# A change to a kernel

A Trainium2 kernel in raw Bass. Each change is traced through the code before it is run; then its result is given, and at the end why.

## The inputs

From the reference program:

~~~python
kernel_name = 'mk_gnn_resnorm_d4_gnn_r8_7c959f'
~~~

The reference program's inputs, by name, type and shape:

~~~text
x: float32 [6250, 128]
src: int32 [106250]
dst: int32 [106250]
edge_attr_128: float32 [106250, 128]
edge_attr_50: float32 [106250, 50]
edge_weight: float32 [106250]
edge_weight_n2: float32 [106250]
L0_gnn_W: float32 [128, 128]
L0_gnn_a: float32 [1, 256]
L1_gnn_W0: float32 [128, 128]
L1_gnn_W1: float32 [128, 128]
L2_gnn_Wq: float32 [128, 128]
L2_gnn_bq: float32 [128]
L2_gnn_Wk: float32 [128, 128]
L2_gnn_bk: float32 [128]
L2_gnn_Wv: float32 [128, 128]
L2_gnn_bv: float32 [128]
L2_gnn_We: float32 [128, 8]
L2_gnn_be: float32 [8]
L2_gnn_Wo: float32 [128, 128]
L2_gnn_bo: float32 [128]
L3_gnn_fw1: float32 [50, 128]
L3_gnn_fb1: float32 [128]
L3_gnn_fw2: float32 [128, 128]
L3_gnn_fb2: float32 [128]
L3_gnn_aw1: float32 [128, 128]
L3_gnn_ab1: float32 [128]
L3_gnn_aw2: float32 [128, 128]
L3_gnn_ab2: float32 [128]
L3_gnn_ow1: float32 [128, 128]
L3_gnn_ob1: float32 [128]
L3_gnn_ow2: float32 [128, 128]
L3_gnn_ob2: float32 [128]
~~~

## The kernel

This version passes the check below. Parts that the changes do not touch are left out, as marked.

~~~python
import concourse.bass as bass
from concourse import mybir
from contextlib import ExitStack, contextmanager
P = 128
D = 128
N = 6250
E = 106250
NG = 50
NH, HD = 8, 16
NB = -(-N // P)
NN = NB * P
CH = 8
NC = 832
EP = P * NC
CHUNKS = NC // CH
FULLC = E // P
REST = E - P * FULLC
SLOTS = 4
PW = 64
SW = 16
W0 = 132
W2 = 144
KVW = D + NH * (HD + 1)
BIG = 1e30
GB = 7
GROUPS = NB // GB
F32, BF16, I32 = mybir.dt.float32, mybir.dt.bfloat16, mybir.dt.int32
# ... lines 28 to 31 left out
def semaphores(nc):
    held = []
    def sem(name):
        held.append(nc.alloc_semaphore(name=name))
        return held[-1]
    yield sem
# ... lines 38 to 50 left out
def again(eng, sem, i, unit):
    if not (isinstance(i, int) and i == 0):
        eng.wait_ge(sem, i * unit)
# ... lines 54 to 57 left out
def gnn(nc, t, out):
    top = ExitStack()
    with top:
        def keep(name, shape, dt=F32):
            return top.enter_context(nc.sbuf_tensor(name, shape, dt))
        def dram(name, shape):
            return nc.dram_tensor(name, shape, F32, kind="Internal").ap()
# ... lines 65 to 72 left out
        base = [keep(f"base{k}", [P, NB]) for k in range(2)]
        count = [keep(f"count{k}", [P, NB]) for k in range(2)]
        has = [keep(f"has{k}", [P, NB]) for k in range(2)]
        endi = [keep(f"endi{k}", [P, NB + 2 * GB], I32) for k in range(2)]
        carryi = [keep(f"carryi{k}", [P, 1], I32) for k in range(2)]
        goes = [keep(f"goes{k}", [P, P]) for k in range(2)]
        goesT = [keep(f"goesT{k}", [P, P]) for k in range(2)]
# ... lines 80 to 86 stand in the diff
        NS = NC + 2 * CH
        src_d = keep("src_d", [P, NS], I32)
        meta_d = keep("meta_d", [P, NS, 5])
        dst_s = keep("dst_s", [P, NS], I32)
        src_s = keep("src_s", [P, NS], I32)
        meta_s = keep("meta_s", [P, NS, 2 + NH])
# ... lines 93 to 97 left out
        fw1 = keep("fw1", [P, D])
        fw2, aw1, aw2, ow1, ow2 = (keep(n, [P, D]) for n in ("fw2", "aw1", "aw2", "ow1", "ow2"))
        fb1, ab1, ob1 = (keep(n, [P, 1]) for n in ("fb1", "ab1", "ob1"))
        fb2, ab2, ob2 = (keep(n, [P, D]) for n in ("fb2", "ab2", "ob2"))
        T0, T1, TQ = dram("T0", (NN, W0)), dram("T1", (NN, D)), dram("TQ", (NN, D))
        TH, T3, TKV = dram("TH", (NN, D)), dram("T3", (NN, D)), dram("TKV", (NN, KVW))
# ... lines 104 to 109 stand in the diff
                col_i = ctx.enter_context(nc.sbuf_tensor("col_i", [P, P], I32))
                part_i = ctx.enter_context(nc.sbuf_tensor("part_i", [P, 1], I32))
                colf = ctx.enter_context(nc.sbuf_tensor("colf", [P, P], F32))
                raw = ctx.enter_context(nc.sbuf_tensor("raw", [P, 3, D], F32))
                acol = ctx.enter_context(nc.sbuf_tensor("acol", [P, 2], F32))
                keys = [ctx.enter_context(nc.sbuf_tensor(f"keys{k}", [P, NC], I32)) for k in range(2)]
                cut = ctx.enter_context(nc.sbuf_tensor("cut", [P, NC], I32))
# ... lines 117 to 125 left out
                iotas, cleared, loaded, consts, wT, risen_all, a01 = (
                    sem(n)
# ... lines 128 to 156 left out
                def _(sp):
                    sp.wait_ge(cleared, 13)
                    for to, of in loads:
                        sp.dma_start(to, of).then_inc(loaded, 16)
                @block.gpsimd
                def _(pool):
                    nc.gpsimd.iota(col_i[:, :], pattern=[[1, P]], base=0, channel_multiplier=0).then_inc(iotas, 1)
                    nc.gpsimd.iota(part_i[:, :], pattern=[[0, 1]], base=0, channel_multiplier=1).then_inc(iotas, 1)
# ... lines 165 to 229 left out
                def _(pe):
                    pe.wait_ge(consts, 1)
                    pe.wait_ge(loaded, 16 * len(loads))
                    for k in range(3):
                        m = nc.tensor.transpose(psT[:, k, :], raw[:, k, :], ident[:, :])
                    m.then_inc(wT, 1)
                    pe.wait_ge(risen_all, 1)
                    nc.tensor.matmul(psF[:, :], risen[:, :], ones[:, 0:1], start=True, stop=True)
                    nc.tensor.matmul(psA[:, :], raw[:, 0, :], acol[:, :], start=True, stop=True).then_inc(a01, 1)
        def attr_loads(sp, source, width, dst, slots, free, unit, ready, rest):
            view = source[0:P * FULLC].rearrange("(p c) f -> p c f", p=P)
            def step(i, h):
                again(sp, free[h], i, unit)
                sp.dma_start(dst(h), view[:, bass.ds((i * slots + h) * CH, CH), :]).then_inc(ready[h], 16)
# ... lines 244 to 253 left out
        def count_edges(inkeys):
            inputs, hi, lo, scores = inkeys
            with semaphores(nc) as sem, ExitStack() as ctx:
# ... lines 257 to 265 left out
                s = {n: sem(n) for n in (
                    "ea_rest", "hot", "counted", "flipped",
                    "eaT_ready", "scored", "score_kept", "zb_ready", "all_counted", "between", "total")}
                ea_ready = [sem(f"ea_ready{h}") for h in range(4)]
                ea_free = [sem(f"ea_free{h}") for h in range(4)]
                block = ctx.enter_context(nc.Block())
                @block.sync
                def _(sp):
                    attr_loads(sp, t["edge_attr_128"], D, lambda h: ea[:, h], 4, ea_free, 1, ea_ready, s["ea_rest"])
                @block.vector
                def _(dve):
# ... lines 277 to 288 left out
                    def score(i, h):
                        k0 = i * 2 + h
                        dve.wait_ge(s["scored"], k0 + 1)
                        v.tensor_tensor(scores[:, bass.ds(k0 * CH, CH), 2:2 + NH], psS[h][:, :, :],
                                        over(be[:, :], CH), ALU.add).then_inc(s["score_kept"], 1)
# ... lines 294 to 314 left out
                def _(act):
                    def step(i, h):
                        k0 = i * 4 + h
                        if not (isinstance(k0, int) and k0 < 2):
                            act.wait_ge(s["scored"], k0 - 1)
                        act.wait_ge(s["flipped"], k0 + 1)
                        nc.scalar.copy(eaT[:, h % 2, :], psE[h % 2][:, :]).then_inc(s["eaT_ready"], 1)
                        act.sem_inc(ea_free[h], 1)
                    each(act, CHUNKS, 4, step)
# ... lines 324 to 365 left out
        def sort_edges(inkeys, order):
            inputs, hi, lo, scores = inkeys
            k, tag = order, "ds"[order]
            rw, table = ((PW, sorted_d), (SW, sorted_s))[k]
            fields, nfield = ((inputs, 4), (scores, 2 + NH))[k]
            SL = 4
            with semaphores(nc) as sem, ExitStack() as ctx:
                def sb(n, shape, dt=F32):
                    return ctx.enter_context(nc.sbuf_tensor(f"so{tag}_{n}", shape, dt))
# ... lines 375 to 378 left out
                run = sb("run", [P, CH, NB])
# ... lines 380 to 388 left out
                s = {n: sem(f"so{tag}_{n}") for n in (
                    "cleared", "rest", "hot", "flipped", "BT", "alike", "masked", "added", "run", "ranked",
                    "placed", "fields", "go")}
                sent = [sem(f"so{tag}_sent{h}") for h in range(SL)]
                attrs = [sem(f"so{tag}_attrs{h}") for h in range(SL)] if k == 0 else None
                block = ctx.enter_context(nc.Block())
                def since(eng, sem_, i, h, back):
                    if not (isinstance(i, int) and i * SL + h < back):
                        eng.wait_ge(sem_, i * SL + h + 1 - back)
# ... lines 398 to 401 left out
                    def _(sp):
                        sp.wait_ge(s["cleared"], 1)
                        attr_loads(sp, t["edge_attr_50"], NG, lambda h: rec[:, h, :, 4:4 + NG], SL,
                                   sent, 16 * CH, attrs, s["rest"])
                @block.gpsimd
                def _(pool):
                    def step(i, h):
                        pool.wait_ge(s["placed"], i * SL + h + 1)
                        if k == 0:
                            pool.wait_ge(attrs[h], 16 * (i + 1))
                        pool.wait_ge(s["fields"], i * SL + h + 1)
                        pool.sem_inc(s["go"], 1)
                        for j in range(CH):
                            nc.gpsimd.indirect_dma_start(
                                out=table[:, :], out_offset=bass.IndirectOffsetOnAxis(ap=pos[:, h, j:j + 1], axis=0),
                                in_=rec[:, h, j, :], in_offset=None).then_inc(sent[h], 16)
                    each(pool, CHUNKS, SL, step)
                    for h in range(SL):
                        pool.wait_ge(sent[h], 16 * CH * (CHUNKS // SL))
                @block.vector
                def _(dve):
                    v = nc.vector
                    v.memset(rec[:, :, :, :], 0.0).then_inc(s["cleared"], 1)
                    def hot(i, h):
# ... lines 426 to 429 left out
                        v.tensor_tensor(B[:, h], over(iota[:, :], CH),
                                        along(lo[k][:, bass.ds(k0 * CH, CH)], P), ALU.is_equal).then_inc(s["hot"], 1)
                    def mask(i, h):
                        since(dve, s["ranked"], i, h, 2)
                        dve.wait_ge(s["alike"], i * SL + h + 1)
                        v.tensor_tensor(M[:, h % 2], psQ[h % 2][:, :, :], over(later[:, :], CH),
                                        ALU.mult).then_inc(s["masked"], 1)
# ... lines 437 to 456 left out
                def _(act):
                    act.wait_ge(s["added"], 1)
                    nc.scalar.copy(run[:, 0, :], psR[:, 0:NB]).then_inc(s["run"], 1)
# ... lines 460 to 464 left out
                    def count_(i, h):
                        k0 = i * SL + h
                        again(act, sent[h], i, 16 * CH)
                        nc.scalar.copy(rec[:, h, :, 0:nfield], fields[:, bass.ds(k0 * CH, CH), :]).then_inc(
                            s["fields"], 1)
                        for j in range(CH):
                            act.wait_ge(s["added"], k0 * CH + j + 2)
                            nc.scalar.copy(run[:, (j + 1) % CH, :], psR[:, 0:NB]).then_inc(s["run"], 1)
# ... lines 473 to 479 left out
                def _(pe):
# ... lines 481 to 495 left out
                    def rank(i, h):
# ... lines 497 to 499 left out
                        for j in range(CH):
                            pe.wait_ge(s["run"], k0 * CH + j + 1)
# ... lines 502 to 514 left out
        def take(order):
            tag = "ds"[order]
            GC, rw, table = NC // 16, (PW, SW)[order], (sorted_d, sorted_s)[order]
            with semaphores(nc) as sem, ExitStack() as ctx:
                r = ctx.enter_context(nc.sbuf_tensor(f"rec{tag}", [P, 2, GC, rw], F32))
                landed = [sem(f"landed{tag}{h}") for h in range(2)]
                taken = sem(f"taken{tag}")
                block = ctx.enter_context(nc.Block())
                @block.sync
                def _(sp):
                    for g in range(16):
                        if g > 1:
                            sp.wait_ge(taken, g - 1)
                        sp.dma_start(r[:, g % 2], table.rearrange("(p c) w -> p c w", p=P)[
                            :, g * GC:(g + 1) * GC, :]).then_inc(landed[g % 2], 16)
                @block.vector
                def _(dve):
                    v = nc.vector
                    for g in range(16):
                        dve.wait_ge(landed[g % 2], 16 * (g // 2 + 1))
                        cs, f = slice(g * GC, (g + 1) * GC), r[:, g % 2]
                        if order == 0:
                            v.tensor_copy(src_d[:, cs], f[:, :, 0])
                            v.tensor_copy(meta_d[:, cs, 2], f[:, :, 1])
                            v.tensor_copy(meta_d[:, cs, 4], f[:, :, 2])
                            v.tensor_copy(key[0][:, cs], f[:, :, 3]).then_inc(taken, 1)
                        else:
                            v.tensor_copy(dst_s[:, cs], f[:, :, 0])
                            v.tensor_copy(src_s[:, cs], f[:, :, 1])
                            v.tensor_copy(key[1][:, cs], f[:, :, 1])
                            v.tensor_copy(meta_s[:, cs, 2:2 + NH], f[:, :, 2:2 + NH]).then_inc(taken, 1)
        def order_edges():
            with semaphores(nc) as sem, ExitStack() as ctx:
                alike = ctx.enter_context(nc.sbuf_tensor("alike", [P, NC], F32))
                run = ctx.enter_context(nc.sbuf_tensor("run", [P, 1], F32))
                flag = ctx.enter_context(nc.sbuf_tensor("flag", [P, 4], F32))
                last = ctx.enter_context(nc.sbuf_tensor("last", [P, NB], F32))
                past = ctx.enter_context(nc.sbuf_tensor("past", [P, 1], F32))
                psK = [ctx.enter_context(nc.psum_tensor(f"psK{k}", [P, P], F32)) for k in range(4)]
                s = {n: sem("or_" + n) for n in (
# ... lines 555 to 557 left out
                def _(dve):
# ... lines 559 to 571 left out
                    for k in range(2):
                        v.scalar_tensor_tensor(out=goes[k][:, :], in0=psK[k][:, :], scalar=key[k][:, NC - 1:NC],
                                               in1=later[:, :], op0=ALU.is_equal, op1=ALU.mult)
                    v.drain().then_inc(s["goes"], 1)
                    dve.wait_ge(s["turned"], 1)
                    for k in range(2):
# ... lines 578 to 583 stand in the diff
                        v.tensor_scalar(alike[:, :], key[k][:, :], key[k][:, 0:1], None, ALU.is_equal)
                        v.tensor_reduce(flag[:, 0:1], goesT[k][:, :], AX.X, ALU.max)
                        v.tensor_reduce(flag[:, 1:2], goes[k][:, :], AX.X, ALU.max)
                        v.drain()
                        v.tensor_reduce(run[:, :], alike[:, :], AX.X, ALU.add)
# ... lines 589 to 594 left out
                        v.scalar_tensor_tensor(out=flag[:, 3:4], in0=part[:, :], scalar=float(NC - 1), in1=run[:, :],
                                               op0=ALU.mult, op1=ALU.add)
                        v.drain()
                        v.tensor_scalar(flag[:, 3:4], flag[:, 3:4], float(-1 - EP), None, ALU.add)
                        v.drain()
# ... lines 600 to 610 stand in the diff
                    for k in range(2):
                        m = nc.tensor.matmul(psK[k][:, :], key[k][:, 0:1].to_broadcast([P, P]), ident[:, :],
                                             start=True, stop=True)
                    m.then_inc(s["firsts"], 1)
                    pe.wait_ge(s["goes"], 1)
                    for k in range(2):
                        m = nc.tensor.transpose(psK[2 + k][:, :], goes[k][:, :], ident[:, :])
                    m.then_inc(s["turned"], 1)
        def spread_ad():
            with semaphores(nc) as sem, ExitStack() as ctx:
# ... lines 621 to 624 left out
                s = {n: sem("ad_" + n) for n in ("zeroed", "written", "sown", "first",
# ... lines 626 to 628 left out
                def _(dve):
                    v = nc.vector
                    v.memset(filled[:, :], 0.0).then_inc(s["clear"], 1)
                    v.tensor_copy(same[:, :], meta_d[:, 0:NC, 0])
                    dve.wait_ge(s["back"], 16)
                    dve.wait_ge(s["first"], 16)
                    dve.wait_ge(s["zeroed"], 16)
                    v.tensor_copy(sown[:, 0:1], first[:, :])
                    v.drain()
                    v.tensor_tensor_scan(filled[:, :], same[:, :], sown[:, :], 0.0, ALU.mult, ALU.add)
                    v.drain()
                    v.tensor_copy(meta_d[:, 0:NC, 3], filled[:, :])
                @block.sync
                def _(sp):
                    sp.wait_ge(s["clear"], 1)
                    sp.dma_start(ADE[0:EP].rearrange("(p c) w -> p (c w)", p=P), filled[:, :]).then_inc(s["zeroed"], 16)
                    with nc.allow_non_contiguous_dma(reason="a column of a node table"):
                        sp.dma_start(ADT.rearrange("(b p) w -> p (b w)", p=P), AD[:, :]).then_inc(s["written"], 16)
                    sp.wait_ge(s["sown"], 16 * NB)
                    sp.dma_start(sown[:, :], ADE[0:EP].rearrange("(p c) w -> p (c w)", p=P)).then_inc(s["back"], 16)
                @block.gpsimd
                def _(pool):
                    pool.wait_ge(s["zeroed"], 16)
                    for b in range(NB):
                        nc.gpsimd.indirect_dma_start(
                            out=ADE[:, :], out_offset=bass.IndirectOffsetOnAxis(ap=starti[:, b:b + 1], axis=0),
                            in_=AD[:, b:b + 1], in_offset=None).then_inc(s["sown"], 16)
                    pool.wait_ge(s["written"], 16)
# ... lines 657 to 662 stand in the diff
            meta = (meta_d, meta_s)[k]
            nf = meta[:, 0:1, :].shape[2]
            width = {0: W0, 1: D, 2: W2, 3: D}[layer]
# ... lines 666 to 673 stand in the diff
                got_rows = [sb(f"rows{m}", [P, SLOTS, CH, w]) for m, (_, w, _) in enumerate(gathers)]
                G = got_rows[0]
                ix = sb("ix", [P, len(gathers), SLOTS, CH], I32)
                mb = sb("mb", [P, SLOTS, CH, nf])
                O = sb("O", [P, SLOTS, CH, width])
                top_ = sb("top", [P, SLOTS, CH + 1, heads])
                sc = sb("sc", [P, SLOTS, 3, CH, heads])
# ... lines 681 to 686 stand in the diff
                    filt = sb("filt", [P, CH, D])
                    hT = sb("hT", [P, 2, CH * P])
                    psT = ctx.enter_context(nc.psum_tensor(f"{tag}_psT", [P, CH // 2 * P], F32))
# ... lines 690 to 696 stand in the diff
                at_here = [sem(f"{tag}_at{h}") for h in range(SLOTS)]
                at_last = [sem(f"{tag}_al{h}") for h in range(SLOTS)]
                unit = 16 * CH * len(gathers)
                block = ctx.enter_context(nc.Block())
                def since(eng, sem, i, h, back):
                    if not (isinstance(i, int) and i * SLOTS + h < back):
                        eng.wait_ge(sem, i * SLOTS + h + 1 - back)
                def after(i, h, n):
                    return i + (h + n) // SLOTS, (h + n) % SLOTS
                @block.gpsimd
                def _(pool):
                    def step(i, h):
                        since(pool, s["done"], i, h, SLOTS)
                        pool.wait_ge(s["fields"], i * SLOTS + h + 1)
                        pool.sem_inc(s["go"], 1)
                        for j in range(CH):
                            for m, (tab, w, _) in enumerate(gathers):
                                nc.gpsimd.indirect_dma_start(
                                    out=got_rows[m][:, h, j, :], out_offset=None, in_=tab[:, :],
                                    in_offset=bass.IndirectOffsetOnAxis(ap=ix[:, m, h, j:j + 1], axis=0)
                                ).then_inc(got[h], 16)
                    each(pool, CHUNKS, SLOTS, step)
                @block.sync
                def _(sp):
                    sview = states[0:EP].rearrange("(p c) w -> p c w", p=P)
                    cut, whole = divmod(E - (P - 1) * NC, CH)
                    def sorted_load(c, k0, h):
                        sp.dma_start(at[:, h, :, 4:4 + NG], sorted_d.rearrange("(p c) w -> p c w", p=P)[
                            :, bass.ds(k0 * CH, CH), 4:4 + NG]).then_inc(at_here[h], 16)
                    def given_load(c, k0, h):
                        src_ = t["edge_attr_50"]
                        rows = src_[0:(P - 1) * NC].rearrange("(p c) w -> p c w", c=NC)
                        if c is None or c < cut:
                            last = src_[(P - 1) * NC:(P - 1) * NC + cut * CH].unsqueeze(0)
                            sp.dma_start(at[P - 1:P, h, :, 4:4 + NG], last[:, bass.ds(k0 * CH, CH), :]).then_inc(
                                at_last[h], 16)
                        else:
                            n = whole if c == cut else 1
                            last = src_[(P - 1) * NC + cut * CH:(P - 1) * NC + cut * CH + n].unsqueeze(0)
# ... lines 736 to 754 stand in the diff
                            for c in range(first, first + SLOTS):
                                step(c // SLOTS, c % SLOTS, c)
                            with sp.Fori(first // SLOTS + 1, CHUNKS // SLOTS - 1) as i:
                                for h in range(SLOTS):
# ... lines 759 to 765 stand in the diff
                        with sp.If(sp.value_load(mixed[0:1, 0:1], min_val=0, max_val=1) > 0):
                            for h in range(SLOTS):
                                sp.sem_inc(at_last[h], 16 * (CHUNKS // SLOTS))
                            run(sorted_load)
                        with sp.Else():
# ... lines 771 to 776 stand in the diff
                        again(act, got[h], i, unit)
                        since(act, s["done"], i, h, SLOTS)
                        for m, (_, _, idx) in enumerate(gathers):
                            nc.scalar.copy(ix[:, m, h, :], idx[:, bass.ds(c0, CH)])
                        nc.scalar.copy(mb[:, h, :, :], meta[:, bass.ds(c0, CH), :]).then_inc(s["fields"], 1)
                    def hidden(i, h):
                        k0 = i * SLOTS + h
                        act.wait_ge(s["at_turned"], k0 + 1)
                        nc.scalar.copy(aT[:, :], psT[:, :]).then_inc(s["aT"], 1)
                        since(act, s["filters"], i, h, 2)
                        act.wait_ge(s["hidden"], k0 + 1)
# ... lines 788 to 793 left out
                    def step(i, h):
# ... lines 795 to 799 left out
                        if layer == 1:
                            act.wait_ge(s["fields"], k0 + 1)
# ... lines 802 to 804 left out
                            m.then_inc(s["messages"], 1)
                        if soft:
                            act.wait_ge(s["diffs"], k0 + 1)
                            nc.scalar.activation(coef[:, h], sc[:, h, 1:3], ACT.Exp).then_inc(s["coefs"], 1)
                        if layer == 0:
                            act.wait_ge(s["coefs"], k0 + 1)
                            for j in range(CH):
                                m = nc.scalar.activation(G[:, h, j, 0:used], G[:, h, j, 0:used], ACT.Copy,
                                                         scale=coef[:, h, 1, j, :])
                            m.then_inc(s["messages"], 1)
                    each(act, CHUNKS, SLOTS, step, tail=1)
                @block.vector
                def _(dve):
# ... lines 818 to 823 stand in the diff
                    def scores_(i, h):
                        k0, hp = i * SLOTS + h, (h - 1) % SLOTS
                        dve.wait_ge(got[h], (i + 1) * unit)
                        dve.wait_ge(s["fields"], k0 + 1)
                        v.tensor_copy(top_[:, h, 0, :], top_[:, hp, CH, :])
                        if layer == 0:
                            a, b = sc[:, h, 0, :, 0], top_[:, h, 1:CH + 1, 0]
                            v.tensor_tensor(a, G[:, h, :, D + 1], mb[:, h, :, 3], ALU.add)
                            v.drain()
                            v.scalar_tensor_tensor(out=a, in0=a, scalar=0.2, in1=a, op0=ALU.mult, op1=ALU.max)
                            v.drain()
                            v.tensor_tensor(a, a, mb[:, h, :, 2], ALU.mult)
                            v.drain()
# ... lines 837 to 843 stand in the diff
                                            AX.X, ALU.add)
                            v.drain()
                            v.tensor_tensor(sc[:, h, 0, :, :], sc[:, h, 0, :, :], mb[:, h, :, 2:2 + NH], ALU.add)
                            v.drain()
# ... lines 848 to 855 left out
                        v.tensor_tensor(sc[:, h, 1], sc[:, h, 1], top_[:, h, 1:CH + 1, :],
                                        ALU.subtract).then_inc(s["diffs"], 1)
                    def sums(i, h):
                        k0, hp = i * SLOTS + h, (h - 1) % SLOTS
                        if layer in (0, 1):
                            dve.wait_ge(s["messages"], k0 + 1)
                        dve.wait_ge(s["fields"], k0 + 1)
# ... lines 863 to 868 left out
                        if layer == 2:
                            dve.wait_ge(s["coefs"], k0 + 1)
                            V = G[:, h, :, D:KVW].rearrange("p c (h d) -> p c h d", h=NH)
                            v.tensor_tensor(V, V, coef[:, h, 1].unsqueeze(3).to_broadcast([P, CH, NH, HD + 1]), ALU.mult)
                        if layer in (2, 3):
                            v.drain()
                        again(dve, stored[h], i, 16)
# ... lines 876 to 882 stand in the diff
                            if layer == 2:
                                v.tensor_tensor(now.rearrange("p (h d) -> p h d", h=NH),
# ... lines 885 to 891 stand in the diff
                                                           op0=ALU.mult, op1=ALU.add)
                            if j < CH - 1:
                                v.drain()
                        m.then_inc(s["done"], 1)
# ... lines 896 to 906 left out
                if layer == 3:
                    @block.tensor
                    def _(pe):
                        def hidden(i, h):
# ... lines 911 to 918 left out
                            m.then_inc(s["at_turned"], 1)
                            since(pe, s["hT"], i, h, 1)
                            pe.wait_ge(s["aT"], k0 + 1)
# ... lines 922 to 924 left out
                            m.then_inc(s["hidden"], 1)
# ... lines 926 to 939 left out
        def carry_pass(layer, tag, states):
# ... lines 941 to 946 left out
            used = heads * hw
            with semaphores(nc) as sem, ExitStack() as ctx:
                def sb(n, shape):
                    return ctx.enter_context(nc.sbuf_tensor(f"{tag}_{n}", shape, F32))
# ... lines 951 to 957 left out
                s = {n: sem(f"{tag}_{n}") for n in (
# ... lines 959 to 962 left out
                def _(sp):
                    sp.dma_start(states[EP:EP + P, :], zeros[:, 0:width]).then_inc(s["none"], 16)
                    sp.wait_ge(s["none"], 16)
                @block.gpsimd
                def _(pool):
                    pool.wait_ge(s["none"], 16)
                    nc.gpsimd.indirect_dma_start(
                        out=L[:, :], out_offset=None, in_=states[:, :],
                        in_offset=bass.IndirectOffsetOnAxis(ap=carryi[k][:, 0:1], axis=0)).then_inc(s["got"], 16)
                    pool.wait_ge(s["ready"], 1)
                    nc.gpsimd.indirect_dma_start(
                        out=states[:, :], out_offset=bass.IndirectOffsetOnAxis(ap=carryi[k][:, 0:1], axis=0),
                        in_=L[:, :], in_offset=None).then_inc(s["stored"], 16)
                    pool.wait_ge(s["stored"], 16)
                @block.vector
                def _(dve):
                    v = nc.vector
                    if not soft:
                        dve.wait_ge(s["got"], 16)
                        dve.wait_ge(s["summed"], 1)
                        v.tensor_tensor(L[:, :], L[:, :], psC[:, 0:used], ALU.add).then_inc(s["ready"], 1)
# ... lines 984 to 989 left out
                    v.tensor_tensor(val[:, :, :], val[:, :, :], along(best[:, :], P),
                                    ALU.subtract).then_inc(s["exponents"], 1)
                    dve.wait_ge(s["exps"], 1)
                    v.tensor_tensor(val[:, :, :], val[:, :, :], over(goesT[k][:, :], heads),
                                    ALU.mult).then_inc(s["weights"], 1)
# ... lines 995 to 1000 left out
                    v.tensor_tensor(ex[:, 1, :], best[:, :], both[:, :], ALU.subtract).then_inc(s["scales"], 1)
# ... lines 1002 to 1009 left out
                    v.tensor_tensor(L[:, 0:used], L[:, 0:used], C[:, :], ALU.add).then_inc(s["ready"], 1)
                @block.scalar
                def _(act):
                    if soft:
                        act.wait_ge(s["exponents"], 1)
                        nc.scalar.activation(val[:, :, :], val[:, :, :], ACT.Exp).then_inc(s["exps"], 1)
                        act.wait_ge(s["scales"], 1)
                        nc.scalar.activation(ex[:, :, :], ex[:, :, :], ACT.Exp).then_inc(s["scaled"], 1)
# ... lines 1018 to 1036 left out
        def node_pass(tag, layer=None, states=None, hidden=None, dense=None, width=D,
# ... lines 1038 to 1045 left out
            with semaphores(nc) as sem, ExitStack() as ctx:
                def sb(n, shape, dt=F32):
                    return ctx.enter_context(nc.sbuf_tensor(f"{tag}_{n}", shape, dt))
                S = sb("S", [P, 2, GB, sw])
# ... lines 1050 to 1053 left out
                OB = sb("OB", [P, 2, GB, tw])
# ... lines 1055 to 1057 left out
                mv = sb("mv", [P, GB, 2])
                sd = sb("sd", [P, GB])
                psT = ctx.enter_context(nc.psum_tensor(f"{tag}_psT", [P, 8 * P], F32))
                psH = ctx.enter_context(nc.psum_tensor(f"{tag}_psH", [P, 8 * P], F32))
                banks = -(-GB // per)
# ... lines 1063 to 1069 stand in the diff
                def since(eng, sem, i, h, back):
                    if not (isinstance(i, int) and i * 2 + h < back):
                        eng.wait_ge(sem, i * 2 + h + 1 - back)
                def pieces():
# ... lines 1074 to 1076 left out
                if layer is not None:
                    @block.gpsimd
                    def _(pool):
                        def step(i, h):
                            since(pool, s["A"], i, h, 2)
                            pool.wait_ge(s["ix"], i * 2 + h + 1)
                            pool.sem_inc(s["go"], 1)
                            for j in range(GB):
                                nc.gpsimd.indirect_dma_start(
                                    out=S[:, h, j, :], out_offset=None, in_=states[:, :],
                                    in_offset=bass.IndirectOffsetOnAxis(ap=ix[:, h, j:j + 1], axis=0)
                                ).then_inc(got[h], 16)
                        each(pool, GROUPS, 2, step)
                @block.scalar
                def _(act):
                    def step(i, h):
                        k0 = i * 2 + h
                        if layer is None:
                            since(act, s["flipped"], i, h, 2)
                            nc.scalar.copy(A[:, h], X[:, bass.ds(k0 * GB, GB), :]).then_inc(s["A"], 1)
                        if dense is not None:
                            act.wait_ge(s["flipped"], k0 + 1)
                            nc.scalar.copy(AT[:, :], psT[:, 0:GB * P]).then_inc(s["AT"], 1)
                        if hidden is not None:
                            act.wait_ge(s["hid"], k0 + 1)
                            nc.scalar.activation(HT[:, :], psH[:, 0:GB * P], ACT.Silu,
                                                 bias=hidden[1][:, 0:1]).then_inc(s["HT"], 1)
                        if norm is not None:
# ... lines 1105 to 1110 stand in the diff
                        def step(i, h):
                            k0 = i * 2 + h
                            since(pe, s["AT"], i, h, 1)
                            pe.wait_ge(s["A"], k0 + 1)
# ... lines 1115 to 1127 left out
                            pe.wait_ge(s["HT" if hidden is not None else "AT"], k0 + 1)
# ... lines 1129 to 1136 left out
                def _(dve):
# ... lines 1138 to 1147 left out
                    def indices(i, h):
                        k0 = i * 2 + h
                        again(dve, got[h], i, 16 * GB)
                        v.tensor_copy(ix[:, h, :], endi[k][:, bass.ds(k0 * GB, GB)]).then_inc(s["ix"], 1)
                    def combine(i, h):
# ... lines 1153 to 1159 left out
                        if not soft:
                            v.tensor_tensor(A[:, h], S[:, h], along(hs, D), ALU.mult).then_inc(s["A"], 1)
                            return
                        used = heads * hw
# ... lines 1164 to 1175 left out
                        v.tensor_tensor(A[:, h].rearrange("p j (h d) -> p j h d", h=heads), w[:, :, :, 0:hw - 1],
                                        den[:, :, :].unsqueeze(3).to_broadcast([P, GB, heads, hw - 1]),
                                        ALU.mult).then_inc(s["A"], 1)
                        v.drain()
                    def sink(i, h):
# ... lines 1181 to 1227 left out
                        v.tensor_scalar(sd[:, :], mv[:, :, 1], 1e-5, None, ALU.add).then_inc(s["var"], 1)
                        dve.wait_ge(s["std"], k0 + 1)
# ... lines 1230 to 1246 left out
                        indices(0, 1)
                        combine(0, 0)
                    each(dve, GROUPS - 1, 2, step)
                    step((GROUPS - 1) // 2, (GROUPS - 1) % 2, last=True)
# ... lines 1251 to 1256 stand in the diff
                        of = R[:, h] if norm is not None else OB[:, h]
                        if norm == "out" and last:
                            b0 = (GROUPS - 1) * GB
                            sp.dma_start(out[b0 * P:(NB - 1) * P].rearrange("(b p) f -> p b f", p=P),
# ... lines 1261 to 1320 left out
~~~

## The check

Each version is built for the chip and then run in the instruction-level simulator with its race detector on. The run must end, and the outputs must be finite and agree with the reference within bounds. A version can fail by a data race, a semaphore race, a deadlock, NaN or inf, wrong values, a read of memory that it has not written, or a refusal by the build. The simulator fills memory that was never written with NaN and refuses most reads of bytes that still belong to an earlier tile. The race detector takes semaphore waits and drains, with what follows from them, as order. Queue order serves between TensorE's matmuls and transposes, except in the row-tile case below; on another engine it does not order a compute instruction's write after an earlier compute instruction's read, whatever the distance. It also counts as data races, when nothing orders them, two engines on one PSUM bank and 32-partition quadrant, reads included; two matmuls from different row tiles of one tiling mode into one bank and quadrant; and two Pool instructions in which different Q7 cores both read or both write the same 16 partitions, the cores being counted from each operand's start partition. A wait on an engine's compute instruction covers its earlier compute instructions. Most reads of SBUF or PSUM bytes last written under another tensor's name are refused, padding included.

## Change 1, to the kernel above

~~~diff
--- before.py
+++ after.py
@@ -80,7 +80,10 @@
         shut = [keep(f"shut{k}", [P, P]) for k in range(2)]
         ends = keep("ends", [P, W2])
         firsti = keep("firsti", [P, 1], I32)
+        firstq = keep("firstq", [P, 1], I32)
         starti = keep("starti", [P, NB], I32)
+        startq = keep("startq", [P, NB], I32)
+        Qfirst = keep("Qfirst", [P, D])
         key = [keep(f"key{k}", [P, NC]) for k in range(2)]
         mixed = keep("mixed", [1, 1], I32)
         AD = keep("AD", [P, NB])
@@ -104,6 +107,7 @@
         ADT = dram("ADT", (NN, 1))
         sorted_d, sorted_s = dram("sorted_d", (EP, PW)), dram("sorted_s", (EP, SW))
         ADE = dram("ADE", (EP + P, 1))
+        QE = dram("QE", (EP + P, D))
         S0, S1, S2 = (dram(f"S{k}", (EP + P, w)) for k, w in enumerate((W0, D, W2)))
         def setup(inkeys):
             with semaphores(nc) as sem, ExitStack() as ctx:
@@ -578,6 +582,7 @@
                         v.tensor_copy(goesT[k][:, :], psK[2 + k][:, :])
                         v.tensor_scalar(shut[k][:, :], psK[2 + k][:, :], 1.0, BIG, ALU.subtract, ALU.mult)
                     v.tensor_copy(firsti[:, :], key[0][:, 0:1])
+                    v.tensor_copy(firstq[:, :], key[1][:, 0:1])
                     v.tensor_scalar(past[:, :], part[:, :], float(EP), None, ALU.add)
                     v.drain()
                     for k in range(2):
@@ -600,11 +605,13 @@
                         v.tensor_tensor(flag[:, 3:4], flag[:, 3:4], flag[:, 0:1], ALU.mult)
                         v.drain()
                         v.tensor_tensor(carryi[k][:, :], flag[:, 3:4], past[:, :], ALU.add)
-                    v.tensor_scalar(last[:, :], base[0][:, :], past[:, :], None, ALU.subtract)
-                    v.drain()
-                    v.tensor_tensor(last[:, :], last[:, :], has[0][:, :], ALU.mult)
-                    v.drain()
-                    v.tensor_scalar(starti[:, :], last[:, :], past[:, :], None, ALU.add)
+                    for k, start in ((0, starti), (1, startq)):
+                        v.tensor_scalar(last[:, :], base[k][:, :], past[:, :], None, ALU.subtract)
+                        v.drain()
+                        v.tensor_tensor(last[:, :], last[:, :], has[k][:, :], ALU.mult)
+                        v.drain()
+                        v.tensor_scalar(start[:, :], last[:, :], past[:, :], None, ALU.add)
+                        v.drain()
                 @block.tensor
                 def _(pe):
                     pe.wait_ge(s["keys"], 1)
@@ -657,6 +664,7 @@
                     nc.gpsimd.indirect_dma_start(
                         out=first[:, :], out_offset=None, in_=ADT[:, :],
                         in_offset=bass.IndirectOffsetOnAxis(ap=firsti[:, 0:1], axis=0)).then_inc(s["first"], 16)
+        ZEROING = "e1"
         def edge_pass(layer, tag, table, states):
             soft = layer in (0, 2)
             k = 1 if layer == 2 else 0
@@ -666,8 +674,6 @@
             used = {0: D + 1, 1: D, 2: NH * (HD + 1), 3: D}[layer]
             heads = NH if layer == 2 else 1
             gathers = [(table, KVW if layer == 2 else table.shape[1], dst_s if layer == 2 else src_d)]
-            if layer == 2:
-                gathers.append((TQ, D, src_s))
             with semaphores(nc) as sem, ExitStack() as ctx:
                 def sb(n, shape, dt=F32):
                     return ctx.enter_context(nc.sbuf_tensor(f"{tag}_{n}", shape, dt))
@@ -681,6 +687,10 @@
                 coef = sb("coef", [P, SLOTS, 2, CH, heads])
                 if layer == 2:
                     prod = sb("prod", [P, CH, D])
+                    Q = sb("Q", [P, SLOTS, CH, D])
+                    q_here = [sem(f"{tag}_q{h}") for h in range(SLOTS)]
+                if tag == ZEROING:
+                    blank = sb("blank", [P, CH, D])
                 if layer == 3:
                     at = sb("at", [P, SLOTS, CH, PW])
                     aT = sb("aT", [P, CH // 2 * P])
@@ -690,7 +700,7 @@
                     psH = ctx.enter_context(nc.psum_tensor(f"{tag}_psH", [P, CH * P], F32))
                     psW = [ctx.enter_context(nc.psum_tensor(f"{tag}_psW{h}", [P, CH, P], F32)) for h in range(2)]
                 s = {n: sem(f"{tag}_{n}") for n in (
-                    "fields", "go", "done", "clear", "diffs", "coefs", "messages", "at_turned", "aT", "hidden",
+                    "fields", "go", "done", "clear", "blank", "blanked", "diffs", "coefs", "messages", "at_turned", "aT", "hidden",
                     "hT", "filters")}
                 got = [sem(f"{tag}_got{h}") for h in range(SLOTS)]
                 stored = [sem(f"{tag}_stored{h}") for h in range(SLOTS)]
@@ -736,19 +746,25 @@
                             sp.dma_start(at[P - 1:P, h, 0:n, 4:4 + NG], last).then_inc(at_last[h], 16)
                         sp.dma_start(at[0:P - 1, h, :, 4:4 + NG], rows[:, bass.ds(k0 * CH, CH), :]).then_inc(
                             at_here[h], 16)
-                    def run(load):
+                    qview = QE[0:EP].rearrange("(p c) w -> p c w", p=P)
+                    def query_load(c, k0, h):
+                        sp.dma_start(Q[:, h, :, :], qview[:, bass.ds(k0 * CH, CH), :]).then_inc(q_here[h], 16)
+                    def run(load, lead=2):
                         def fetch(i, h, c=None):
-                            since(sp, s["at_turned"], i, h, SLOTS)
+                            since(sp, s["done" if layer == 2 else "at_turned"], i, h, SLOTS)
                             load(c, i * SLOTS + h, h)
                         def step(i, h, c=None):
-                            if load is not None and not (c is not None and c + 2 >= CHUNKS):
-                                fetch(i + (h + 2) // SLOTS, (h + 2) % SLOTS, None if c is None else c + 2)
+                            if load is not None and not (c is not None and c + lead >= CHUNKS):
+                                fetch(*after(i, h, lead), None if c is None else c + lead)
+                            if tag == ZEROING:
+                                sp.dma_start(qview[:, bass.ds((i * SLOTS + h) * CH, CH), :],
+                                             blank[:, :, :]).then_inc(s["blanked"], 16)
                             sp.wait_ge(s["done"], i * SLOTS + h + 1)
                             sp.dma_start(sview[:, bass.ds((i * SLOTS + h) * CH, CH), :], O[:, h, :, :]).then_inc(
                                 stored[h], 16)
                         if load is not None:
-                            fetch(0, 0)
-                            fetch(0, 1)
+                            for h in range(lead):
+                                fetch(0, h)
                         first = (cut - 2) // SLOTS * SLOTS if load is given_load else CHUNKS - SLOTS
                         each(sp, first, SLOTS, step)
                         if load is given_load:
@@ -759,7 +775,11 @@
                                     step(i, h, cut + 1)
                         for c in range(CHUNKS - SLOTS, CHUNKS):
                             step(c // SLOTS, c % SLOTS, c)
-                    if layer != 3:
+                    if tag == ZEROING:
+                        sp.wait_ge(s["blank"], 1)
+                    if layer == 2:
+                        run(query_load, lead=3)
+                    elif layer != 3:
                         run(None)
                     else:
                         sp.wait_ge(s["clear"], 1)
@@ -771,6 +791,8 @@
                             run(given_load)
                     for h in range(SLOTS):
                         sp.wait_ge(stored[h], 16 * (CHUNKS // SLOTS))
+                    if tag == ZEROING:
+                        sp.wait_ge(s["blanked"], 16 * CHUNKS)
                 @block.scalar
                 def _(act):
                     def fetch(i, h, c0):
@@ -818,6 +840,10 @@
                     v = nc.vector
                     if layer == 3:
                         v.memset(at[:, :, :, :], 0.0).then_inc(s["clear"], 1)
+                    if tag == ZEROING:
+                        v.memset(blank[:, :, :], 0.0).then_inc(s["blank"], 1)
+                    if layer == 2:
+                        v.memset(Q[:, SLOTS - 1, :, :], 0.0)
                     v.memset(O[:, :, :, :], 0.0)
                     v.memset(top_[:, :, :, :], 0.0)
                     v.drain()
@@ -837,7 +863,19 @@
                             v.tensor_tensor_scan(b, mb[:, h, :, 0], a, top_[:, h, 0, :], ALU.mult, ALU.max)
                             v.drain()
                         else:
-                            Q = got_rows[1]
+                            dve.wait_ge(q_here[h], (i + 1) * 16)
+                            if isinstance(i, int) and i * SLOTS + h == 0:
+                                v.tensor_copy(Q[:, 0, 0, :], Qfirst[:, :])
+                            else:
+                                v.scalar_tensor_tensor(out=Q[:, h, 0, :], in0=Q[:, hp, CH - 1, :],
+                                                       scalar=mb[:, h, 0, 0:1], in1=Q[:, h, 0, :],
+                                                       op0=ALU.mult, op1=ALU.add)
+                            v.drain()
+                            for j in range(1, CH):
+                                v.scalar_tensor_tensor(out=Q[:, h, j, :], in0=Q[:, h, j - 1, :],
+                                                       scalar=mb[:, h, j, 0:1], in1=Q[:, h, j, :],
+                                                       op0=ALU.mult, op1=ALU.add)
+                                v.drain()
                             v.tensor_tensor(prod[:, :, :], G[:, h, :, 0:D], Q[:, h, :, :], ALU.mult)
                             v.drain()
                             v.tensor_reduce(sc[:, h, 0, :, :], prod[:, :, :].rearrange("p c (h d) -> p c h d", h=NH),
@@ -876,7 +914,6 @@
                         if layer in (0, 2):
                             at0 = D + 2 if layer == 0 else used
                             v.tensor_copy(O[:, h, :, at0:at0 + heads], top_[:, h, 1:CH + 1, :])
-                        off = D if layer == 2 else 0
                         for j in range(CH):
                             before = O[:, hp, CH - 1, 0:used] if j == 0 else O[:, h, j - 1, 0:used]
                             now = O[:, h, j, 0:used]
@@ -885,7 +922,7 @@
                                                 before.rearrange("p (h d) -> p h d", h=NH),
                                                 along(coef[:, h, 0, j, :], HD + 1), ALU.mult)
                                 v.drain()
-                                m = v.tensor_tensor(now, now, G[:, h, j, off:off + used], ALU.add)
+                                m = v.tensor_tensor(now, now, G[:, h, j, D:D + used], ALU.add)
                             else:
                                 f = coef[:, h, 0, j, :] if layer == 0 else mb[:, h, j, 0:1]
                                 m = v.scalar_tensor_tensor(out=now, in0=before, scalar=f, in1=G[:, h, j, 0:used],
@@ -1063,7 +1100,9 @@
                 psO = ctx.enter_context(nc.psum_tensor(f"{tag}_psO", [P, banks, 512], F32))
                 s = {n: sem(f"{tag}_{n}") for n in (
                     "ix", "go", "A", "flipped", "AT", "hid", "HT", "out", "sunk",
-                    "var", "std", "OB", "x")}
+                    "var", "std", "OB", "x", "queries", "spread")}
+                if table is TKV:
+                    queries = sb("queries", [P, NB, D])
                 got = [sem(f"{tag}_got{h}") for h in range(2)]
                 stored = [sem(f"{tag}_stored{h}") for h in range(2)]
                 block = ctx.enter_context(nc.Block())
@@ -1105,6 +1144,18 @@
                             act.wait_ge(s["var"], k0 + 1)
                             nc.scalar.activation(sd[:, :], sd[:, :], ACT.Sqrt).then_inc(s["std"], 1)
                     each(act, GROUPS, 2, step)
+                if table is TKV:
+                    @block.gpsimd
+                    def _(pool):
+                        pool.wait_ge(s["queries"], 16)
+                        for b in range(NB):
+                            nc.gpsimd.indirect_dma_start(
+                                out=QE[:, :], out_offset=bass.IndirectOffsetOnAxis(ap=startq[:, b:b + 1], axis=0),
+                                in_=queries[:, b, :], in_offset=None).then_inc(s["spread"], 16)
+                        nc.gpsimd.indirect_dma_start(
+                            out=Qfirst[:, :], out_offset=None, in_=TQ[:, :],
+                            in_offset=bass.IndirectOffsetOnAxis(ap=firstq[:, 0:1], axis=0)).then_inc(s["spread"], 16)
+                        pool.wait_ge(s["spread"], 16 * (NB + 1))
                 if dense is not None:
                     @block.tensor
                     def _(pe):
@@ -1251,6 +1302,8 @@
                 @block.sync
                 def _(sp):
                     done = s["sunk"] if norm is None else s["x"]
+                    if table is TKV:
+                        sp.dma_start(queries[:, :, :], TQ.rearrange("(b p) f -> p b f", p=P)).then_inc(s["queries"], 16)
                     def step(i, h, last=False):
                         k0 = i * 2 + h
                         sp.wait_ge(done, k0 + 1)
~~~

### Trace

1. The hunks in order:
- Keeps: `firstq`, `startq`, `Qfirst` (4 + 196 + 512 bytes per partition).
- DRAM `QE`, (EP + P, D).
- `order_edges`: `firstq` from `key[1]`; the start computation loops over k = 0, 1 into `starti` and `startq`.
- `ZEROING = "e1"`; the `(TQ, D, src_s)` gather of layer 2 goes.
- `edge_pass` buffers: `Q` [P, 4, 8, 128], semaphores `q_here[0..3]`, `blank` under tag e1, and "blank"/"blanked".
- SP: `query_load`, `run(load, lead=2)`, zeroing of `QE`, and layer 2 with lead 3.
- DVE: memsets of `blank` and `Q[:, 3]`; a forward fill of Q over chunk rows; `off` becomes D.
- `node_pass` for TKV: `queries` (25,088 bytes), a Pool scatter into `QE`, a gather into `Qfirst`, and an SP load of `TQ`.

2. `order_edges`. For k = 0, `last` is written, drained, multiplied, drained, read into `starti`, drained; then k = 1 rewrites `last`. The new final `v.drain()` stands between the read of `last` and its rewrite. `past` is written before the earlier drain and never altered. `firstq` is an int32 copy of an fp32 column, the same form as `firsti`. This hunk closes.

3. Zeroing of `QE`. SP waits `s["blank"] >= 1`, raised by `v.memset(blank[:, :, :], 0.0)`, before any blank DMA. Chunks are 832 / 8 = 104, so `blanked` ends at 16 × 104 = 1664, exactly the wait at the end. Chunk k0 covers columns 8·k0 to 8·k0 + 7, so rows 0 to EP − 1 are all written once. `blank` is only read afterwards. Whether a pass is actually tagged "e1" and precedes the TKV pass depends on calls left out. Nothing printed speaks against it.

4. The TKV node pass. SP loads `queries` with 16 on `s["queries"]`; Pool waits 16 before the scatters. Then 49 scatters and one gather give 16 × 50 = 800, matching `16 * (NB + 1)`. Does Pool have a second block body when `layer` is set? The call is left out. `queries` is read only by these scatters. Nodes without edges go to rows EP + p, which `qview = QE[0:EP]` never reads. Several scatters can share those spare rows without a wait between them; the Trainium skill's DMA page says two DMAs through one engine are not ordered. Those spare rows carry no result. Whether the detector resolves runtime indices is not printed, so this stays open as a minor doubt.

5. Removed gather. `unit = 16 * CH * len(gathers)` falls from 256 to 128 for layer 2, and every user takes `unit` or iterates over `gathers`, so the counts stay consistent. K/V still sits in `got_rows[0]`; `off` was D there, and `G[:, h, j, D:D + used]` is the same slice. Space: `Q` takes 4·8·128·4 = 16,384 bytes, exactly what the second `got_rows` took.

6. Forward fill on DVE. Chunk 0: `v.tensor_copy(Q[:, 0, 0, :], Qfirst[:, :])` after `q_here[0] >= 16`, then a drain. Rows j = 1 to 7 each read row j − 1 after a drain. Chunk 1 reads `Q[:, 0, 7, :]` after the same drains. With `mb[..., 0]` as a [P, 1] scalar, all operands are SBUF fp32 from partition 0, which is legal. The wait `(i + 1) * 16` counts one DMA per slot per turn.

7. Refill of a slot. At SP step c, `fetch(*after(i, h, lead))` with lead 3 loads chunk c + 3 into slot (c + 3) mod 4, the slot of chunk c − 1. The wait is `done >= c + 3 + 1 - 4 = c`, so `sums` of chunk c − 1 has finished. But scores of chunk c still read `Q[:, hp, CH - 1, :]` from that slot. Does `done = c` cover them? It does if DVE runs scores of chunk c before sums of chunk c − 1; that order is in lines 896 to 906, left out. Middle trip, c = 40: chunk 43 enters slot 3, which held chunk 39, after `done >= 40`; the same question applies. For the last, c = 100 fetches chunk 103, and later c are stopped by `c + lead >= CHUNKS`. This point rests on unseen lines.

8. First fills against the new memset. DVE begins layer 2 with `v.memset(Q[:, SLOTS - 1, :, :], 0.0)`, writing slot 3. SP runs `run(query_load, lead=3)`: `fetch(0, 0)`, `fetch(0, 1)`, `fetch(0, 2)` fill slots 0 to 2, none of which the memset touches. Then step (0, 0) calls `fetch(*after(0, 0, 3))`, that is (0, 3), and loads slot 3.

9. What orders that DMA after the memset? Inside `fetch`, `since(sp, s["done"], 0, 3, 4)` tests `i * SLOTS + h < back`, 3 < 4, and emits no wait. Were i a loop variable, the target would be 0, which is met at once. `sp.wait_ge(s["done"], 1)` comes later in the same step, after the fetch is issued. `sp.wait_ge(s["clear"], 1)` stands only in the layer 3 branch, and the wait on `s["blank"]` only under tag e1. The memset carries no `then_inc`.

10. Does a later line order them from the other side? The DVE's wait on `q_here[3] >= 16` comes in scores of chunk 3, after the memset; it orders the DMA before DVE's later reads, not the DMA against the memset. The `v.drain()` after the memsets orders DVE alone, since SP receives no signal from it. So two writes to all of `Q[:, 3]`, one by DMA and one by DVE, are unordered. With a late memset the loaded queries would even be zeroed.

11. Weighing. The memset and DMA conflict on slot 3 is unordered on every schedule, since no wait reaches SP before the fourth fetch. The slot reuse of step 7 and the spare-row scatters of step 4 are only possible faults, and of the same kind. A build refusal has no printed support. The forecast is a data race on `Q[:, 3]` at the start of the layer 2 edge pass.

Verdict before the run: it fails with a data race (chance of passing: 6 in 100).

### Result

The version failed with a data race.

~~~text
RaceCondition: Single-core race (core 0)
WRITE(e3_Q) without proper synchronization with prior op WRITE(e3_Q) which is DVE instruction #5384, but this WRITE is only synchronized with DVE instructions through #5383. The current op is SDMA packets on HWDGE queue of SP (qSPDynamicHW) engines 0,1,2,3,4,5,6,7,8,9,10,11,12,13,14,15 (#632 on engine 0).
Prior Instruction I-11012 : DVE Memset out=[dt.float32@e3_Q_set+3072:[[4096, 128], [1, 1024]]] mode=Const constant=0 
Current Instruction I-10721 :  SP DMACopy out=[dt.float32@e3_Q_set+3072:[[4096, 128], [1, 1024]]] in=[dt.float32@QE_set+3072:[[106496, 128], [1, 1024]]] queue=qSPDynamicHW mode=Copy oob_is_err=True cce_op=AluOpType.bypass single_packet=False ant_dge_precooked=True  update:S[e3_q3]+=16
~~~

## Trying a fix

Steps 8 to 10 found it: DVE #5384, the `Memset` of `e3_Q`, meets the SP DMACopy from `QE` (#632 on engine 0), ordered only through #5383. Offset 3072 is slot 3. That fetch needs a `done` wait, which also settles step 7.

~~~diff
--- before.py
+++ after.py
@@ -752,5 +752,5 @@
                     def run(load, lead=2):
                         def fetch(i, h, c=None):
-                            since(sp, s["done" if layer == 2 else "at_turned"], i, h, SLOTS)
+                            since(sp, s["done" if layer == 2 else "at_turned"], i, h, SLOTS - 1 if layer == 2 else SLOTS)
                             load(c, i * SLOTS + h, h)
                         def step(i, h, c=None):
~~~

The fetch of chunk 3 now waits for `done` >= 1, which covers the earlier memset; chunks 0 to 2 still load without a wait. Chunk n waits for `done` >= n - 2, so the scores of chunk n - 3 have read row 7 of the slot. A deadlock would need scores of chunk 3 before sums of chunk 0, in left-out lines, which is unlikely. Wrong values from the forward fill remain a smaller risk. Chance of passing: 85 in 100.

The patched version passed the check.

The run confirms that the added `done` wait closes the reported race; the patched version was not run on a chip. It cures the fault with more order than that race needs: only chunk 3's load was unordered with the memset, yet each load from chunk 3 on gives up its overlap with the sums three chunks back. "That fetch needs a `done` wait" is too strong: the memset could go, as no printed line reads its zeros. Step 7's need and the deadlock guess rest on left-out lines.

## Why change 1 failed

The check takes semaphore waits and drains as order; a drain on DVE without a `then_inc` signals nothing to SP. Before the change, layer 2 ran `run(None)`, and no printed memset touched the rows that Pool gathered. Layer 3 shows the guarded form: its memset of `at` raises `s["clear"]`, and SP waits for it.

The Trainium skill's overview calls unsynchronized access to one memory by independent engines a real hazard. A late memset would zero chunk 3's queries on a chip (not run).

The trace in hindsight. The forecast was right, and steps 8 to 10 decided it.

The patched version keeps the spare-row scatters of step 4 and the zeroing of step 3, so the simulator accepts both on these inputs; whether two of those scatters share a spare row in this run is not shown. It puts the refill of step 7 behind one more chunk of `done`, so that refill no longer rests on whether DVE runs scores ahead of sums; whether it needed the wait stays open. The call order behind step 3 stands in left-out lines, but the pass bears it out: rows of `QE` never zeroed would have been read as NaN, and a zeroing after the scatters would have wiped the queries.

To carry over. When a memset or another engine write is added to a buffer slot that a DMA also fills, look for a wait, direct or through other waits, that orders the two, here the first fill after the memset; a reuse wait skipped on the first turn, as with `since`, gives none. Check too whether any read needs the memset's zeros.
